# A change to a kernel

A Trainium2 kernel in raw Bass. Each change is traced through the code before it is run; then its result is given, and at the end why.

## The inputs

The reference program's inputs, by name, type and shape:

~~~text
L0_attn_a_x: float32 [4, 512, 128]
L0_attn_a_q_w: float32 [16, 64, 128]
L0_attn_a_q_b: float32 [16, 1, 64]
L0_attn_a_k_w: float32 [16, 64, 128]
L0_attn_a_k_b: float32 [16, 1, 64]
L0_attn_a_v_w: float32 [16, 64, 128]
L0_attn_a_v_b: float32 [16, 1, 64]
L0_attn_a_l_w: float32 [128, 1024]
L0_attn_a_l_b: float32 [1, 128]
L0_attn_b_w_attn: float32 [384, 128]
L0_attn_b_w_proj: float32 [128, 128]
L0_ffn_Wr: float32 [128, 16]
L0_ffn_Wg: float32 [16, 128, 64]
L0_ffn_Wu: float32 [16, 128, 64]
L0_ffn_Wd: float32 [16, 64, 128]
L0_ffn_Sg: float32 [128, 128]
L0_ffn_Su: float32 [128, 128]
L0_ffn_Sd: float32 [128, 128]
L1_attn_a_slope_rate: float32 [8, 1, 1]
L1_attn_a_qkvu_w: float32 [512, 128]
L1_attn_a_qkvu_b: float32 [512]
L1_attn_a_out_w: float32 [128, 128]
L1_attn_a_out_b: float32 [128]
L1_attn_a_theta: float32 [8, 1, 16]
L1_attn_b_w_norm_in: float32 [128]
L1_attn_b_w_norm_out: float32 [128]
L1_attn_b_router_w1: float32 [128, 64]
L1_attn_b_router_w2: float32 [64, 3]
L1_attn_b_router_b2: float32 [3]
L1_attn_b_ttt_w1: float32 [128, 32]
L1_attn_b_ttt_b1: float32 [32]
L1_attn_b_ttt_w2: float32 [32, 32]
L1_attn_b_ttt_b2: float32 [32]
L1_attn_b_lambdas: float32 [8]
L1_attn_b_slr_wq1: float32 [128, 32]
L1_attn_b_slr_wq2: float32 [128, 32]
L1_attn_b_slr_wk1: float32 [128, 32]
L1_attn_b_slr_wk2: float32 [128, 32]
L1_attn_b_slr_wv: float32 [128, 32]
L1_attn_b_slr_wo: float32 [32, 128]
L1_attn_b_slr_lam: float32 []
L1_attn_b_landmarks: float32 [64, 128]
L1_attn_b_mix_w: float32 [256, 128]
L1_attn_b_bus_compress: float32 [128, 128]
L1_attn_b_bus_expand: float32 [128, 128]
L1_attn_b_bus_publish: float32 [128, 128]
L1_ffn_W1: float32 [512, 128]
L1_ffn_b1: float32 [512]
L1_ffn_W2: float32 [128, 512]
L1_ffn_b2: float32 [128]
L2_attn_a_Wq: float32 [128, 128]
L2_attn_a_bq: float32 [128]
L2_attn_a_Wk: float32 [128, 128]
L2_attn_a_bk: float32 [128]
L2_attn_a_Wv: float32 [128, 128]
L2_attn_a_bv: float32 [128]
L2_attn_a_Wo: float32 [128, 128]
L2_attn_a_bo: float32 [128]
L2_attn_a_beta: float32 [1]
L2_attn_b_in_proj_w: float32 [512, 128]
L2_attn_b_conv_w: float32 [256, 4]
L2_attn_b_conv_b: float32 [256]
L2_attn_b_x_proj_w: float32 [96, 256]
L2_attn_b_dt_proj_w: float32 [256, 64]
L2_attn_b_dt_proj_b: float32 [256]
L2_attn_b_A_log: float32 [256, 16]
L2_attn_b_D: float32 [256]
L2_attn_b_out_proj_w: float32 [128, 256]
L2_ffn_gate_w: float32 [8, 128]
L2_ffn_gate_b: float32 [8]
L2_ffn_w1: float32 [8, 128, 176]
L2_ffn_b1: float32 [8, 176]
L2_ffn_w3: float32 [8, 128, 176]
L2_ffn_b3: float32 [8, 176]
L2_ffn_w2: float32 [8, 176, 128]
L2_ffn_b2: float32 [8, 128]
L2_ffn_sw1: float32 [128, 176]
L2_ffn_sb1: float32 [176]
L2_ffn_sw3: float32 [128, 176]
L2_ffn_sb3: float32 [176]
L2_ffn_sw2: float32 [176, 128]
L2_ffn_sb2: float32 [128]
L3_attn_a_qkv_w: float32 [128, 384]
L3_attn_a_qkv_b: float32 [384]
L3_attn_a_out_w: float32 [128, 128]
L3_attn_a_out_b: float32 [128]
L3_attn_b_in_proj_w: float32 [128, 512]
L3_attn_b_conv_w: float32 [256, 1, 4]
L3_attn_b_conv_b: float32 [256]
L3_attn_b_x_proj_w: float32 [256, 96]
L3_attn_b_dt_proj_w: float32 [64, 256]
L3_attn_b_dt_proj_b: float32 [256]
L3_attn_b_A_log: float32 [256, 16]
L3_attn_b_D_param: float32 [256]
L3_attn_b_out_proj_w: float32 [256, 128]
L3_ffn_wf: float32 [128, 128]
L3_ffn_uf: float32 [128, 128]
L3_ffn_bf: float32 [128]
L3_ffn_wi: float32 [128, 128]
L3_ffn_ui: float32 [128, 128]
L3_ffn_bi: float32 [128]
L3_ffn_wc: float32 [128, 128]
L3_ffn_uc: float32 [128, 128]
L3_ffn_bc: float32 [128]
L3_ffn_wo: float32 [128, 128]
L3_ffn_uo: float32 [128, 128]
L3_ffn_bo: float32 [128]
L3_ffn_in_c: float32 [128]
~~~

## The kernel

This version passes the check below. Parts that the changes do not touch are left out, as marked.

~~~python
from contextlib import ExitStack
import numpy as np
import concourse.bass as bass
from concourse import mybir
F32 = mybir.dt.float32
BF16 = mybir.dt.bfloat16
ALU = mybir.AluOpType
ACT = mybir.ActivationFunctionType
AX = mybir.AxisListType
B, S, D = 4, 512, 128
P = 128
TT = S // P
# ... lines 13 to 17 left out
        self.sem, self.per = sem, per
    def at(self, b, k):
        return b * self.per + k
class Layer:
    def __init__(self, nc, name, core, groups, **signals):
        self.nc, self.name, self.core = nc, name, core
# ... lines 24 to 34 left out
    def sb(self, key, shape, dt=F32):
        return self.ctx.enter_context(self.nc.sbuf_tensor(f"{self.name}_{key}", shape, dt))
    def ps(self, key, shape, dt=F32):
        return self.ctx.enter_context(self.nc.psum_tensor(f"{self.name}_{key}", shape, dt))
    def close(self):
        self.ctx.close()
        self.core.spent = self.sems
# ... lines 42 to 52 left out
    def w(self, group, name, lo=0, hi=None):
        at, rows, width = self.columns[group][name]
        hi = width if hi is None else hi
        return self.weights[group][0:rows, at + lo:at + hi]
    def all_rows(self, group, name):
        at, _, width = self.columns[group][name]
# ... lines 59 to 64 left out
    L = Layer(nc, name, core, [],
              centred=B,
              square=B,
              kept=B,
              var=B,
              eps=B,
# ... lines 71 to 83 left out
            def _(pe):
                for step in range(B + 3):
                    if step < B:
                        pe.matmul(banks[:, step, :], core.w("const", "centre"), core.x[:, step * S:(step + 1) * S],
                                  start=True, stop=True).then_inc(L["centred"].sem, 1)
                    b = step - 1
                    if 0 <= b < B:
                        pe.wait_ge(L["square"].sem, L["square"].at(0, b + 1))
                        for t in range(TT):
                            mm = pe.matmul(ps_var[:, b, t:t + 1], square[:, b, t * P:(t + 1) * P],
                                           core.w("const", "mean", 0, 1), start=True, stop=True)
                        mm.then_inc(L["var"].sem, 1)
                    b = step - 3
                    if b >= 0:
                        pe.wait_ge(L["diag"].sem, L["diag"].at(0, b + 1))
                        pe.wait_ge(L["kept"].sem, L["kept"].at(0, b + 1))
                        pe.matmul(banks[:, b, :], core.w("const", "ones"), diag[:, b, :, :], start=True, stop=True)\
                            .then_inc(L["spread"].sem, 1)
            @block.scalar
            def _(act):
                for b in range(B):
                    act.wait_ge(L["centred"].sem, L["centred"].at(0, b + 1))
                    act.activation(square[:, b, :], banks[:, b, :], ACT.Square).then_inc(L["square"].sem, 1)
# ... lines 107 to 127 left out
                        dve.wait_ge(L["spread"].sem, L["spread"].at(0, b + 1))
# ... lines 129 to 131 left out
            def _(pool):
                for b in range(B):
                    pool.wait_ge(L["eps"].sem, L["eps"].at(0, b + 1))
                    pool.tensor_tensor(small[:, 1, b, :], small[:, 0, b, :], core.w("const", "minus_half", 0, TT), ALU.pow)\
                        .then_inc(L["rstd"].sem, 1)
# ... lines 137 to 142 left out
        self.L, self.banks, self.steps, self.last = L, banks, steps, last
# ... lines 144 to 161 left out
        L, n = self.L, b - self.first
# ... lines 163 to 194 left out
        pool.tensor_tensor(self.small[:, 1, :], self.small[:, 0, :], self.L.core.w("const", "minus_half", 0, TT), ALU.pow)\
# ... lines 196 to 200 left out
        dve.tensor_tensor(self.diag_sb[:, :, :], self.L.core.w("const", "eye").unsqueeze(1).to_broadcast([P, TT, P]),
                          self.small[:, 1, :].unsqueeze(2).to_broadcast([P, TT, P]), ALU.mult)\
# ... lines 203 to 215 left out
HEADS, HD = 16, 64
def query_softmax_attention(nc, core, name, inner):
    PAIRS = HEADS // 2
# ... lines 219 to 221 left out
    L = Layer(nc, name, core, ["mha"], **NextNorm.SIGNALS,
              v_ps=2 * TT * B, v_sb=2 * TT * B, qk_ps=2 * GROUPS, qk_sb=2 * GROUPS,
              scores=STEPS, top=STEPS, shift=STEPS, probs=2 * STEPS, inverse=STEPS, vs=STEPS,
              ctx_ps=STEPS, ctx_sb=GROUPS, joined=GROUPS, done=GROUPS)
    with L.ctx:
        w = lambda n, lo, hi: core.w("mha", n, lo, hi)
        scale = float(HD) ** -0.5
# ... lines 229 to 389 left out
            def _(act):
                bias_qk(act, 0)
                exps(act, 0)
                exps(act, 1)
                bias_qk(act, 1)
                for p in range(SLOTS):
                    g, odd = divmod(p, 2)
                    if p + 1 < SLOTS:
                        exps(act, 2 * p + 2)
                        exps(act, 2 * p + 3)
                    if odd and g + 2 < GROUPS:
                        bias_qk(act, g + 2)
                    if finished(p, 3) is not None:
                        nx.square(act, finished(p, 3))
                if inner == B:
                    nx.square(act, B - 1)
# ... lines 406 to 444 left out
            def _(pool):
                for p in range(SLOTS):
                    scale_v(pool, 2 * p)
                    scale_v(pool, 2 * p + 1)
                    if finished(p, 5) is not None:
                        nx.rstd(pool, finished(p, 5))
                if inner == B:
                    nx.rstd(pool, B - 1)
# ... lines 453 to 455 left out
def routed_ffn(nc, core, name, group, E, routed, shared, gated, inner, last_in):
    NT = routed + shared
    N = B * NT
    PARTS = 3 * E
    NTOK = B * TT
    L = Layer(nc, name, core, [group], **NextNorm.SIGNALS, **NextNorm.LAST,
              logits=1, route=23, expd=1, turned=1, parts_in=1, weights=B, weights_in=B,
              up=N, first=N, product=N, silu=N, spread=B * routed, hidden=B * routed, down=N, added=B, cast=4, done=B)
    with L.ctx:
# ... lines 465 to 470 left out
        parts_wide = L.sb("parts", [P, NTOK, P], BF16)
        parts = parts_wide[:, :, 0:PARTS].rearrange("p t (a e) -> p t a e", e=E)
# ... lines 473 to 530 left out
                .then_inc(L["spread"].sem, 1)
# ... lines 532 to 585 left out
            dve.wait_ge(L["spread"].sem, L["spread"].at(0, routed_before(n) + 1))
# ... lines 587 to 698 left out
            def _(act):
                if last_in:
                    late.square(act, B - 1)
                for n in range(END):
                    if n < N:
                        factor(act, n)
                        if gated and n:
                            silu(act, n - 1)
                    elif gated and n == N:
                        silu(act, N - 1)
                    if n == 4:
                        act.wait_ge(L["route"].sem, L["route"].at(0, 2))
                        act.activation(e[:, :, :], e[:, :, :], ACT.Exp).then_inc(L["expd"].sem, 1)
                    if n == 11:
                        take_parts(act)
                    if gated and 12 <= n < 12 + B:
                        take_weights(act, n - 12)
                    if normed(n, 2) is not None:
                        nx.square(act, normed(n, 2))
                if inner == B:
                    nx.square(act, B - 1)
# ... lines 720 to 767 left out
            def _(pool):
                pool.tensor_copy(eye16[:, :], eye).then_inc(L["cast"].sem, 1)
                pool.memset(parts_wide[:, :, :], 0.0).then_inc(L["cast"].sem, 1)
                if last_in:
                    late.rstd(pool, B - 1)
                pool.memset(cw_rows[:, :], 0.0).then_inc(L["cast"].sem, 1)
                pool.tensor_copy(pick16[:, :], core.all_rows(group, "pick")).then_inc(L["cast"].sem, 1)
                for b in range(inner):
                    nx.rstd(pool, b)
    L.close()
KH, KHD = 16, 8
KJ, KG = 4, 4
# ... lines 780 to 790 left out
def keep_attention(nc, core, name, inner, last_in):
    ROUNDS = DROPPED // 8
    PAIRS = B * KJ * TT
    SLOTS = B * KT * TT
    L = Layer(nc, name, core, ["keep", "bitffn"], **NextNorm.SIGNALS, **NextNorm.LAST, eye16=1, later16=1, blank=3, rowsum=2, total=1, gamma=2, scaled=2, rounded=2, clipped=2, ones_first=1, ones_rows=2 * B - 1, v_one=1,
              front=2 * B, high=2 * B, rest=2 * B, mid=2 * B, low=2 * B, loaded=16 * 24 * B,
              s1=B * SPB, top1=B * SPB, exp1=B * KJ * 16, fold1=B * KJ, sum1=B * KJ * 2, total1=B * KJ * 2, inv1=B * KJ * TT, hits=B * KJ * TT,
              choice=2 * ROUNDS + 13, masked0=64, masked1=64, masked2=64, masked3=64,
              s2=SLOTS, top2=SLOTS, lower=4 * B * KT, rows=B * KT, q2=B * KT,
              st=2 * SLOTS, exp2=2 * SLOTS, av=PAIRS, c_sb=B * KJ, c_turn=B * KJ, c_inv=B * KJ, c_out=B * KJ,
              pv=B, v=B, o_turn=B, o_sb=B, projected=B, done=B)
    with L.ctx:
        w = lambda n, *a: core.w("keep", n, *a)
        scale = float(KHD) ** -0.5
        eye = core.w("const", "eye")
        eye16, later16 = L.sb("eye16", [P, P], BF16), L.sb("later16", [P, P], BF16)
        parts = L.sb("parts", [P, 2, 3, S], BF16)
# ... lines 808 to 816 left out
        low = L.sb("low", [P, 2, TT, P], BF16)
# ... lines 818 to 829 left out
        probs1, at = {}, 0
# ... lines 831 to 857 left out
                .then_inc(L["front"].sem, 1)
        def high_part(act, b, i):
            n = 2 * b + i
            act.wait_ge(L["front"].sem, L["front"].at(0, n + 1))
# ... lines 862 to 868 left out
                dve.wait_ge(L["low"].sem, L["low"].at(0, n - 1))
# ... lines 870 to 881 left out
                .then_inc(L["low"].sem, 1)
# ... lines 883 to 909 left out
            sync.wait_ge(L["low"].sem, L["low"].at(0, n + 1))
# ... lines 911 to 1024 left out
            dve.tensor_tensor_scan(cum, core.w("const", "ones_s", 0, OLD), eq, 0.0, ALU.mult, ALU.add)\
# ... lines 1026 to 1350 left out
                            pool.tensor_copy(stack[:, b, i, :, :].bitcast(F32), core.w("const", ("q_ones", "k_ones")[i])
                                             .unsqueeze(2).to_broadcast([P, KT, S // 2]))\
# ... lines 1353 to 1369 left out
            def _(sync):
                for b in range(B):
                    for i in range(2):
                        if b or i == 0:
                            load_stacks(sync, b, i)
                load_masks(sync)
    L.close()
LH, LHD = 8, 16
FG = 2
HG = LH // FG
LROWS = 32
def linear_attention(nc, core, name, inner, last_in):
    L = Layer(nc, name, core, ["light"], **NextNorm.SIGNALS, **NextNorm.LAST, masks=LH, growth=1, blank=2, angle=16, table=FG,
              proj=4 * B, feats=4 * B, rot=4 * B, pv=B, v=B, vpad=B, v_late=B, vw=B, pu=B, u=B,
              kturn=FG * B, ktok=FG * B, states=B, state=B,
              energy=FG * B, masked=LH * B, mixed=B, square=B, gated=B,
              var=B, eps=B, rstd=B, diag=B, spread=B, scaled=B, projected=B, done=B)
    with L.ctx:
# ... lines 1388 to 1398 left out
        state = L.sb("state", [P, 2, FG, TT, HG * LHD])
# ... lines 1400 to 1402 left out
        front = L.ps("front", [P, 2, S])
# ... lines 1404 to 1424 left out
                    pe.wait_ge(L["state"].sem, L["state"].at(0, b))
# ... lines 1426 to 1468 left out
            pe.wait_ge(L["state"].sem, L["state"].at(0, b + 1))
# ... lines 1470 to 1494 left out
                .then_inc(L["spread"].sem, 1)
# ... lines 1496 to 1526 left out
            dve.tensor_scalar(t0, core.w("const", "token"), w("theta", j, j + 1), None, ALU.mult)\
# ... lines 1528 to 1571 left out
                .then_inc(L["state"].sem, 1)
# ... lines 1573 to 1583 left out
            dve.wait_ge(L["spread"].sem, L["spread"].at(0, b))
# ... lines 1585 to 1587 left out
            dve.wait_ge(L["spread"].sem, L["spread"].at(0, b + 1))
# ... lines 1589 to 1720 left out
                        pool.tensor_tensor(sums[:, 1, :], sums[:, 0, :], core.w("const", "minus_half", 0, TT), ALU.pow)\
# ... lines 1722 to 1749 left out
    L = Layer(nc, name, core, ["bitffn"], **NextNorm.SIGNALS, **NextNorm.LAST, up=N, hidden=N, down=N, done=B)
# ... lines 1751 to 1777 left out
            def _(pe):
                if last_in:
                    late.centre(pe, B - 1)
                for n in range(END):
                    if n < N:
                        widen(pe, n)
                    if 0 <= n - 2 < N:
                        narrow(pe, n - 2)
                    if n == 2 and last_in:
                        late.var(pe, B - 1)
                    if n == 5 and last_in:
                        late.spread(pe, B - 1)
                    if normed(n, 3) is not None:
                        if last_in:
                            pe.wait_ge(L["in_xn"].sem, L["in_xn"].at(0, 1))
                        nx.centre(pe, normed(n, 3))
                    if normed(n, 5) is not None:
                        nx.var(pe, normed(n, 5))
                    if normed(n, 7) is not None:
                        nx.spread(pe, normed(n, 7))
            @block.scalar
            def _(act):
                if last_in:
                    late.square(act, B - 1)
                for n in range(END):
                    if n < N:
                        m = n % FT
                        act.wait_ge(L["up"].sem, L["up"].at(0, n + 1))
                        act.wait_ge(L["down"].sem, L["down"].at(0, max(n - 2, 0)))
                        act.activation(h[:, n % 3, :], up[:, n % 3, :], ACT.Relu, bias=b1[:, m:m + 1])\
                            .then_inc(L["hidden"].sem, 1)
                    if normed(n, 4) is not None:
                        nx.square(act, normed(n, 4))
            @block.vector
            def _(dve):
                if last_in:
                    late.keep(dve, B - 1)
                    late.eps(dve, B - 1)
                    late.diag(dve, B - 1)
                    late.scale(dve, B - 1)
                for n in range(END):
                    if normed(n, 2) is not None or n == N + 2 and inner < B:
                        b = (n - 2) // FT - 1
                        x = core.x[:, b * S:(b + 1) * S]
                        dve.wait_ge(L["down"].sem, L["down"].at(0, FT * (b + 1)))
                        dve.scalar_tensor_tensor(out=x, in0=out[:, b % 2, :], scalar=b2, in1=x, op0=ALU.add,
                                                 op1=ALU.add).then_inc(L["done"].sem, 1)
                    if normed(n, 8) is not None:
                        nx.scale(dve, normed(n, 8))
                    if normed(n, 4) is not None:
                        nx.keep(dve, normed(n, 4))
                    if normed(n, 6) is not None:
                        nx.eps(dve, normed(n, 6))
                        nx.diag(dve, normed(n, 6))
            @block.gpsimd
            def _(pool):
                if last_in:
                    late.rstd(pool, B - 1)
                for b in range(inner):
                    nx.rstd(pool, b)
# ... lines 1838 to 1841 left out
def landmark_layer(nc, core, name, inner, last_in):
    NU = B * TT
    L = Layer(nc, name, core, ["slr"], **NextNorm.SIGNALS, **NextNorm.LAST, lam=2, chain=3, chain_sb=3,
              sq=B, var=B, eps=B, rstd=B, diag=B, spread=B, xl=B, drive=B, ema=B, wide_q=B,
              q=B, q_sb=B, k=B, k_sb=B, v_ps=B, v_sb=B,
              hid=1, hid_sb=2, lscore=1, arc=8, lexp=1, wide=3, logit=1, router=7, rexp=1,
              scores=NU, highest=NU, top=NU, probs=2 * NU, ratio=2 * NU, mixp=NU, turn=NU, turn_sb=NU,
              averaged=B, inv=B, ctx=B, ctx_turn=B, ctx_sb=B, slr=B, joined=2 * B, mix=B, sq_out=B, mix_sb=B,
              var_out=B, eps_out=B, rstd_out=B, diag_out=B, spread_out=B, scaled=B, result=B, bus=B, bus_sb=B,
              done=B)
    with L.ctx:
# ... lines 1853 to 1877 left out
        drive = (joined, mix)
# ... lines 1879 to 2080 left out
        def scan(dve, b):
            dve.wait_ge(L["drive"].sem, L["drive"].at(0, b + 1))
            dve.tensor_tensor_scan(ema[:, b, :], lam_row[:, :], drive[b % 2][:, :], 0.0, ALU.mult, ALU.add)\
                .then_inc(L["ema"].sem, 1)
# ... lines 2085 to 2089 left out
        def widen(dve):
# ... lines 2091 to 2095 left out
            dve.tensor_tensor(wide[:, :, :], hid[:, 0, :].unsqueeze(2).to_broadcast([64, B, P]),
                              hid[:, 1, :].unsqueeze(2).to_broadcast([64, B, P]), ALU.mult).then_inc(L["wide"].sem, 1)
# ... lines 2098 to 2193 left out
        with nc.Block() as block:
# ... lines 2195 to 2306 left out
            def _(dve):
                dve.tensor_copy(lam_row[:, :], w("lam").to_broadcast([P, S])).then_inc(L["lam"].sem, 1)
# ... lines 2309 to 2378 left out
            def _(pool):
# ... lines 2380 to 2383 left out
                def widen_last(b):
                    pool.wait_ge(L["xl"].sem, L["xl"].at(0, b + 1))
                    pool.tensor_copy(qwide[:, b, :], xl[:, b, S - 1:S].to_broadcast([P, P])).then_inc(L["wide_q"].sem, 1)
# ... lines 2387 to 2407 left out
def pair_attention(nc, core, name, inner, last_in):
# ... lines 2409 to 2411 left out
    with L.ctx:
# ... lines 2413 to 2509 left out
        with nc.Block() as block:
# ... lines 2511 to 2534 left out
            def _(act):
                act.activation(col[:, 0, 2:3], w("beta"), ACT.Exp).then_inc(L["expb"].sem, 1)
                if last_in:
                    late.square(act, B - 1)
                for a in range(B + 2):
                    o = a - 1
                    if is_batch(a):
                        soften(act, a, k, "k", ps_k, "soft_k", 1)
                        take_v(act, a)
                        soften(act, a, q, "q", ps_q, "soft_q", 0)
                    if normed(o):
                        nx.square(act, o)
# ... lines 2547 to 2594 left out
            def _(pool):
                if last_in:
                    late.rstd(pool, B - 1)
                for b in range(inner):
                    nx.rstd(pool, b)
    L.close()
def cell(nc, core, name, last_in):
    L = Layer(nc, name, core, ["cell"], **NextNorm.LAST, start=1, gates=3 * B, opened=3 * B, kept=B, new=B, state=B,
              first=B, answer=B, answered=B, done=B)
    with L.ctx:
# ... lines 2605 to 2607 left out
        ps = L.ps("ps", [P, 2, 3, S])
        out = L.ps("out", [P, 2, S])
# ... lines 2610 to 2612 left out
        def from_input(pe, b):
# ... lines 2614 to 2617 left out
            for j, m in enumerate(("wf", "wi", "wc")):
                pe.matmul(ps[:, b % 2, j, :], w(m), xn(b), start=True, stop=False)
        def from_state(pe, b):
            pe.wait_ge(L["start"].sem, L["start"].at(0, 1))
            pe.wait_ge(L["state"].sem, L["state"].at(0, b))
            for j, m in enumerate(("uf", "ui", "uc")):
                pe.matmul(ps[:, b % 2, j, :], w(m), c[:, :], start=False, stop=True).then_inc(L["gates"].sem, 1)
# ... lines 2625 to 2629 left out
        def answer_state(pe, b):
            pe.wait_ge(L["state"].sem, L["state"].at(0, B))
            pe.matmul(out[:, b % 2, :], w("uo"), c[:, :], start=False, stop=True).then_inc(L["answer"].sem, 1)
        with nc.Block() as block:
# ... lines 2634 to 2657 left out
            def _(act):
                if last_in:
                    late.square(act, B - 1)
                for b in range(B):
                    for j, (to, fn, bias) in enumerate(((f, ACT.Sigmoid, "bf"), (i_, ACT.Sigmoid, "bi"),
                                                        (n_, ACT.Tanh, "bc"))):
                        act.wait_ge(L["gates"].sem, L["gates"].at(0, 3 * b + j + 1))
                        if j == 0:
                            act.wait_ge(L["kept"].sem, L["kept"].at(0, b))
                        if j == 1:
                            act.wait_ge(L["new"].sem, L["new"].at(0, b))
                        act.activation(to[:, :], ps[:, b % 2, j, :], fn, bias=w(bias)).then_inc(L["opened"].sem, 1)
                for b in range(B):
                    act.wait_ge(L["answer"].sem, L["answer"].at(0, b + 1))
                    act.wait_ge(L["done"].sem, L["done"].at(0, max(b - 1, 0)))
                    if b == 0:
                        act.wait_ge(L["state"].sem, L["state"].at(0, B))
                    act.activation(h[:, b % 2, :], out[:, b % 2, :], ACT.Tanh, bias=w("bo"))\
                        .then_inc(L["answered"].sem, 1)
            @block.vector
            def _(dve):
                dve.tensor_copy(c[:, :], w("in_c").to_broadcast([P, S])).then_inc(L["start"].sem, 1)
# ... lines 2680 to 2682 left out
                for b in range(B):
                    dve.wait_ge(L["opened"].sem, L["opened"].at(0, 3 * b + 1))
                    dve.wait_ge(L["start"].sem, L["start"].at(0, 1))
                    dve.wait_ge(L["state"].sem, L["state"].at(0, b))
# ... lines 2687 to 2691 left out
                    dve.tensor_tensor(c[:, :], ig[:, :], h[:, 0, :], ALU.add).then_inc(L["state"].sem, 1)
# ... lines 2693 to 2700 left out
            def _(pool):
                if last_in:
                    late.rstd(pool, B - 1)
    L.close()
DI, NS, CONV, RANK = 256, 16, 4, 64
CT = DI // P
def state_space(nc, core, name, g, inner, last_in):
    PAIRS = B * NS
    RING = 3
    L = Layer(nc, name, core, [g], **NextNorm.SIGNALS, **NextNorm.LAST, consts=1, a_exp=1, a_neg=1, taps=CT,
              skip_diag=CT,
# ... lines 2712 to 2719 stand in the diff
        w = lambda n, *at: core.w(g, n, *at)
        w_taps = L.sb("w_taps", [P, CONV, DI])
        skip_diag = L.sb("skip_diag", [P, CT, P])
        zs, delta = (L.sb(n, [P, 2, CT, S]) for n in ("zs", "delta"))
        u, du = (L.sb(n, [P, CT, S]) for n in ("u", "du"))
        low = L.sb("low", [P, S])
        rest = low[R:2 * R, :]
# ... lines 2727 to 2751 stand in the diff
                pe.wait_ge(L["soft_pos"].sem, L["soft_pos"].at(b, CT))
            if b == 1 and t == 0 and last_in:
# ... lines 2754 to 2762 left out
        def project_x(pe, b, t, taps):
            if taps[0] == 0 and b == 1 and t == 0:
                pe.wait_ge(L["soft_abs"].sem, L["soft_abs"].at(0, CT))
                pe.wait_ge(L["soft_pos"].sem, L["soft_pos"].at(0, CT))
# ... lines 2767 to 2772 left out
            ps = x_bank(b, t)
            for back in taps:
                mm = pe.matmul(ps[:, back:], w_taps[:, CONV - 1 - back, t * P:(t + 1) * P],
# ... lines 2776 to 2779 left out
        def project_low(pe, b):
# ... lines 2781 to 2784 left out
            mm.then_inc(L["low"].sem, 1)
        def project_delta(pe, b, t):
            pe.wait_ge(L["low_sb"].sem, L["low_sb"].at(b, 1))
            if b and t:
                pe.wait_ge(L["soft_abs"].sem, L["soft_abs"].at(b, t))
                pe.wait_ge(L["soft_pos"].sem, L["soft_pos"].at(b, t))
            pe.matmul(pre_bank(b, t), core.all_rows(g, "w_dt")[P - RANK:, t * P:(t + 1) * P], low[P - RANK:, :],
                      start=True, stop=True).then_inc(L["pre"].sem, 1)
        def project_out(pe, b):
            pe.wait_ge(L["gated"].sem, L["gated"].at(b, CT))
            if b + 2 < B:
                pe.wait_ge(L["soft_abs"].sem, L["soft_abs"].at(b + 2, CT))
                pe.wait_ge(L["soft_pos"].sem, L["soft_pos"].at(b + 2, CT))
            if b == B - 2:
                pe.wait_ge(L["nx_xn"].sem, L["nx_xn"].at(0, 1))
            if b == B - 1:
                pe.wait_ge(L["nx_xn"].sem, L["nx_xn"].at(0, B - 1))
# ... lines 2802 to 2822 stand in the diff
                pe.wait_ge(L["gated"].sem, L["gated"].at(b - 1, t + 1))
            else:
                pe.wait_ge(L["skip_diag"].sem, L["skip_diag"].at(0, t + 1))
            pe.matmul(py[:, t, :], skip_diag[:, t, :], u[:, t, :], start=True, stop=False, skip_group_check=True)
        def add_up(pe, k):
            pe.wait_ge(L["read"].sem, L["read"].at(0, k + 1))
            for t in range(CT):
                mm = pe.matmul(py[:, t, :], eye, read[:, k % 2, t, :], start=False, stop=k % NS == NS - 1,
                               skip_group_check=True)
            mm.then_inc(L["summed"].sem, 1)
        def between(pe, b, n):
            if b + 1 < B:
# ... lines 2835 to 2839 left out
                    project_delta(pe, b + 1, (n - 7) // 2)
                if n == 11 and b:
                    project_out(pe, b - 1)
                if b == 0 and last_in:
                    if n == 10:
                        late.centre(pe, B - 1)
                    if n == 11:
                        late.var(pe, B - 1)
                    if n == 13:
                        late.spread(pe, B - 1)
# ... lines 2850 to 2874 left out
        def raw_z(act, b, t):
# ... lines 2876 to 2878 left out
            act.activation(zs[:, b % 2, t, :], front[:, :], ACT.Copy).then_inc(L["zraw"].sem, 1)
        def raw_x(act, b):
            act.wait_ge(L["xps"].sem, L["xps"].at(b, 1))
            act.wait_ge(L["du"].sem, L["du"].at(b - 1, CT))
            act.wait_ge(L["summed"].sem, L["summed"].at(b - 1, 1))
            act.activation(u[:, 0, :], front[:, :], ACT.Identity, bias=w("conv_b", 0, 1)).then_inc(L["xraw"].sem, 1)
        def silu_z(act, b, t):
            if b:
                act.wait_ge(L["zraw"].sem, L["zraw"].at(b - 1, t + 1))
                act.activation(zs[:, b % 2, t, :], zs[:, b % 2, t, :], ACT.Silu).then_inc(L["zs"].sem, 1)
            else:
                act.wait_ge(L["zps"].sem, L["zps"].at(0, t + 1))
                act.activation(zs[:, 0, t, :], z_bank(0, t), ACT.Silu).then_inc(L["zs"].sem, 1)
        def silu_x(act, b, t):
            act.wait_ge(L["xps"].sem, L["xps"].at(b, t + 1))
            if b:
                act.wait_ge(L["du"].sem, L["du"].at(b - 1, CT))
                act.wait_ge(L["summed"].sem, L["summed"].at(b - 1, 1))
# ... lines 2897 to 2901 left out
        def magnitude(act, b, t):
            act.wait_ge(L["pre"].sem, L["pre"].at(b, t + 1))
            if b >= 2:
                act.wait_ge(L["decay"].sem, L["decay"].at(b - 1, 0))
            act.activation(delta[:, b % 2, t, :], pre_bank(b, t), ACT.Abs, bias=w("dt_b", t, t + 1))\
                .then_inc(L["soft_abs"].sem, 1)
        def positive_part(act, b, t):
            act.wait_ge(L["pre"].sem, L["pre"].at(b, t + 1))
            if b:
                act.wait_ge(L["delta"].sem, L["delta"].at(b - 1, t + 1))
            act.activation(positive[:, t, :], pre_bank(b, t), ACT.Relu, bias=w("dt_b", t, t + 1))\
                .then_inc(L["soft_pos"].sem, 1)
        def soft_exp(act, b, t):
            act.wait_ge(L["soft_abs"].sem, L["soft_abs"].at(b, t + 1))
            act.activation(delta[:, b % 2, t, :], delta[:, b % 2, t, :], ACT.Exp, scale=-1.0)\
                .then_inc(L["soft_exp"].sem, 1)
        def soft_log(act, b, t):
            act.wait_ge(L["soft_exp"].sem, L["soft_exp"].at(b, t + 1))
            act.activation(delta[:, b % 2, t, :], delta[:, b % 2, t, :], ACT.Ln, bias=1.0)\
                .then_inc(L["soft_log"].sem, 1)
        def copy_low(act, b):
            act.wait_ge(L["low"].sem, L["low"].at(b, 1))
# ... lines 2924 to 2950 stand in the diff
            dve.wait_ge(L["split"].sem, L["split"].at(b, 1))
            dve.tensor_tensor(rest[:, :], low[0:R, :], hi, ALU.subtract).then_inc(L["split"].sem, 1)
            dve.wait_ge(L["split"].sem, L["split"].at(b, 2))
            dve.tensor_copy(to[R:2 * R, :], rest[:, :]).then_inc(L["split"].sem, 1)
            dve.tensor_copy(mid[:, :], rest[:, :]).then_inc(L["split"].sem, 1)
            dve.wait_ge(L["split"].sem, L["split"].at(b, 4))
            dve.tensor_tensor(to[2 * R:3 * R, :], rest[:, :], mid[:, :], ALU.subtract).then_inc(L["split"].sem, 1)
        def add_positive(dve, b, t):
            dve.wait_ge(L["soft_log"].sem, L["soft_log"].at(b, t + 1))
# ... lines 2960 to 2975 stand in the diff
            dve.tensor_tensor(read[:, k % 2, :, :], state[:, k % 2, :, :],
                              pc[:, :].unsqueeze(1).to_broadcast([P, CT, S]), ALU.mult).then_inc(L["read"].sem, 1)
        def gate(dve, b):
            for t in range(CT):
                dve.wait_ge(L["summed"].sem, L["summed"].at(b, NS))
                dve.wait_ge(L["zs"].sem, L["zs"].at(b, t + 1))
                if b:
                    dve.wait_ge(L["projected"].sem, L["projected"].at(b - 1, 1))
                dve.tensor_tensor(y[:, t, :], py[:, t, :], zs[:, b % 2, t, :], ALU.mult).then_inc(L["gated"].sem, 1)
# ... lines 2985 to 2987 left out
        with nc.Block() as block:
            @block.tensor
            def _(pe):
# ... lines 2991 to 2994 left out
                    project_z(pe, 0, t)
                project_low(pe, 0)
# ... lines 2997 to 3006 stand in the diff
                    b, n = divmod(k, NS)
                    if k + 1 < PAIRS:
                        spread_c(pe, k + 1)
                    if b and n == 0:
# ... lines 3011 to 3018 stand in the diff
                    nx.centre(pe, B - 1)
                    nx.var(pe, B - 1)
                    nx.spread(pe, B - 1)
            @block.scalar
            def _(act):
# ... lines 3024 to 3029 left out
                    magnitude(act, 0, t)
                for t in range(CT):
# ... lines 3032 to 3047 stand in the diff
                    if ahead:
                        if n == 3:
# ... lines 3050 to 3074 left out
            def _(dve):
                for t in range(CT):
                    dve.tensor_tensor(w_taps[:, :, t * P:(t + 1) * P],
                                      w("w_in", t * P, (t + 1) * P).unsqueeze(1).to_broadcast([P, CONV, P]),
# ... lines 3079 to 3082 left out
                        .then_inc(L["skip_diag"].sem, 1)
                split_parts(dve, 0)
                for t in range(CT):
# ... lines 3086 to 3091 stand in the diff
                    add_positive(dve, 0, t)
                dve.wait_ge(L["delta"].sem, L["delta"].at(0, CT))
                dve.wait_ge(L["u"].sem, L["u"].at(0, CT))
# ... lines 3095 to 3102 stand in the diff
                        gate(dve, b - 1)
                    if b + 1 < B:
                        if n == 8:
# ... lines 3106 to 3142 left out
                read_out(dve, PAIRS - 1)
# ... lines 3144 to 3147 left out
                if inner == B:
                    nx.keep(dve, B - 1)
# ... lines 3150 to 3159 stand in the diff
                        for t in range(CT if b else 1):
                            pool.wait_ge(L["delta"].sem, L["delta"].at(b, t + 1))
                            pool.wait_ge(L["u"].sem, L["u"].at(b, t + 1))
                            pool.wait_ge(L["drive"].sem, L["drive"].at(b, 0))
# ... lines 3164 to 3174 stand in the diff
                    if b == B - 1 and n in (6, 12):
                        nx.rstd(pool, n // 6 - 1)
# ... lines 3177 to 3183 left out
VARIANTS = 4
def elu_attention(nc, core, name, inner, last_in):
    L = Layer(nc, name, core, ["elu"], **NextNorm.SIGNALS, **NextNorm.LAST, blank=3,
              pq=B, pk=B, relu=2 * B, expo=2 * B, feats=2 * B, variant=B, pv=B, v=B, kturn=B, ktok=B,
              states=B, state=(TT - 1) * B, energy=VARIANTS * B, masked=4 * VARIANTS * B, mixed=VARIANTS * B,
              c_sb=VARIANTS * B, c_turn=VARIANTS * B, norm=2 * VARIANTS * B, outs=VARIANTS * B,
              turned=B, outs_sb=B, projected=B, done=B)
    with L.ctx:
# ... lines 3192 to 3197 left out
        state = L.sb("state", [P, 2, TT - 1, VARIANTS, P])
# ... lines 3199 to 3202 left out
        front = L.ps("front", [P, 2, S])
        heads = L.ps("heads", [P, 4, S])
        pmix, last = L.ps("mix", [P, S]), L.ps("last", [P, S])
# ... lines 3206 to 3211 left out
        def project_q(pe, b):
            if b == B - 1 and last_in:
                pe.wait_ge(L["in_xn"].sem, L["in_xn"].at(0, 1))
            if b:
                pe.wait_ge(L["state"].sem, L["state"].at(0, (TT - 1) * b))
# ... lines 3217 to 3253 left out
        def mix(pe, b, j):
            n = VARIANTS * b + j
            if j == 0:
                pe.wait_ge(L["state"].sem, L["state"].at(0, (TT - 1) * (b + 1)))
            pe.wait_ge(L["masked"].sem, L["masked"].at(0, 4 * (n + 1)))
            pe.wait_ge(L["c_sb"].sem, L["c_sb"].at(0, n))
            for t in range(1, TT):
                pe.matmul(pmix[:, tok(t)], state[:, b % 2, t - 1, j, :], feats[:, b % 2, 0, tok(t)],
# ... lines 3262 to 3297 left out
        def expand(act, b, i):
# ... lines 3299 to 3304 left out
            act.activation(expo[:, i, :], front[:, i, :], ACT.Exp, bias=w(bias)).then_inc(L["expo"].sem, 1)
        def take_keys(act, b):
            act.wait_ge(L["kturn"].sem, L["kturn"].at(0, b + 1))
            act.wait_ge(L["states"].sem, L["states"].at(0, b))
            act.activation(ktok[:, :, :], front[:, 1, :].rearrange("p (t c) -> p t c", t=TT), ACT.Copy)\
                .then_inc(L["ktok"].sem, 1)
        def take_mix(act, b, j):
# ... lines 3312 to 3314 left out
            act.activation(c_sb[:, :], pmix[:, :], ACT.Copy).then_inc(L["c_sb"].sem, 1)
        def take_outs(act, b):
            act.wait_ge(L["turned"].sem, L["turned"].at(0, b + 1))
            act.wait_ge(L["projected"].sem, L["projected"].at(0, b))
            act.activation(outs_t[:, :], front[:, 1, :], ACT.Copy).then_inc(L["outs_sb"].sem, 1)
# ... lines 3320 to 3336 left out
        def take_states(dve, b):
            by_head = lambda m: m.rearrange("p (r j e) -> p r j e", r=4, j=VARIANTS)
            for t in range(1, TT):
# ... lines 3340 to 3343 left out
                dve.tensor_tensor(state[:, b % 2, t - 1, :, :].rearrange("p j (r w) -> p r j w", r=4)[:, :, :, 0:EW],
                                  by_head(front[:, 0, at:at + EH * EW]), by_head(core.w("const", "block16")),
                                  ALU.mult).then_inc(L["state"].sem, 1)
        def mask(dve, b, j):
            n = VARIANTS * b + j
            for r in range(4):
# ... lines 3350 to 3352 left out
                dve.tensor_tensor(energy[:, j % 2, r, :].rearrange("p (t c) -> p t c", t=TT),
                                  heads[:, r, :].rearrange("p (t c) -> p t c", t=TT),
                                  core.w("const", "upper").unsqueeze(1).to_broadcast([P, TT, P]), ALU.mult)\
# ... lines 3356 to 3379 left out
        with nc.Block() as block:
# ... lines 3381 to 3494 left out
            def _(pool):
                pool.memset(vaug[:, :, :, :, 0:EW], 1.0).then_inc(L["blank"].sem, 1)
                pool.memset(vaug[:, :, :, :, EW:EROWS], 0.0).then_inc(L["blank"].sem, 1)
                pool.memset(state[:, :, :, :, :], 0.0).then_inc(L["blank"].sem, 1)
                if last_in:
                    late.rstd(pool, B - 1)
                for a in range(B + 2):
                    o = a - 2
                    if is_batch(a):
                        pool.wait_ge(L["feats"].sem, L["feats"].at(0, 2 * a + 2))
                        if a >= 2:
                            pool.wait_ge(L["energy"].sem, L["energy"].at(0, VARIANTS * (a - 1)))
                        for j in range(VARIANTS):
                            made = pool.tensor_scalar(kvar[:, a % 2, j, :], feats[:, a % 2, 1, :],
                                                      core.w("const", "variant", j, j + 1), None, ALU.mult)
                        made.then_inc(L["variant"].sem, 1)
                    if normed(o):
                        nx.rstd(pool, o)
# ... lines 3513 to 3568 left out
            def _(sync):
                sync.dma_start(x[:, :], x_in).then_inc(landed["x"], 16)
                for g in order:
                    sync.dma_start(weights[g][:, :], groups_in[g]).then_inc(landed[g], 16)
                sync.wait_ge(landed["x"], 16)
                sync.wait_ge(landed["const"], 16)
# ... lines 3575 to 3583 left out
                    def _(sync):
                        for g in late:
                            sync.dma_start(weights[g][:, :], groups_in[g]).then_inc(landed[g], 16)
# ... lines 3587 to 3593 left out
            def _(sync):
                sync.dma_start(out, x[:, :]).then_inc(stored, 16)
                sync.wait_ge(stored, 16)
            @block.gpsimd
            def _(pool):
                core.clear_spent(nc)
# ... lines 3600 to 3718 left out
def pack(matrices):
    at, columns, parts = 0, {}, []
# ... lines 3721 to 3748 left out
~~~

## The check

Each version is built for the chip and then run in the instruction-level simulator with its race detector on. The run must end, and the outputs must be finite and agree with the reference within bounds. A version can fail by a data race, a semaphore race, a deadlock, NaN or inf, wrong values, a read of memory that it has not written, or a refusal by the build. The simulator fills memory that was never written with NaN and refuses most reads of bytes that still belong to an earlier tile.

## Change 1, to the kernel above

~~~diff
--- before.py
+++ after.py
@@ -2712,8 +2712,8 @@
               xps=CT, xraw=1, u=CT, zps=CT, zraw=CT, zs=CT,
               low=1, low_sb=1, split=5,
               pre=CT, soft_abs=CT, soft_exp=CT, soft_log=CT, soft_pos=CT, delta=CT, du=CT,
-              rows_b=NS, bsb=NS, rows_c=NS,
-              decay=2 * NS, drive=NS, state=2 * NS, read=NS, summed=NS,
+              rows_out=16, bsb=16 * (NS // 2), rows_c=NS, zeroed=1,
+              decay=2 * NS, drive=NS, state=NS, read=NS, summed=NS,
               gated=CT, projected=1, done=1)
     with L.ctx:
         R = 2 * NS
@@ -2727,25 +2727,26 @@
         mid_all = L.sb("mid", [2 * R, S], BF16)
         mid = mid_all[R:2 * R, :]
         parts = L.sb("parts", [3 * R, 2, S], BF16)
-        spread16 = L.sb("spread16", [3 * R, R, P], BF16)
+        spread16 = L.sb("spread16", [3 * R, NS, P], BF16)
+        scratch = nc.dram_tensor(f"{name}_rows", (B, NS * S), F32, kind="Internal").ap()
         a = L.sb("a", [P, CT, NS])
-        bsb = L.sb("bsb", [P, RING, S])
+        bsb = L.sb("bsb", [P, RING, 2, S])
         drive = L.sb("drive", [P, RING, CT, S])
         state, read = (L.sb(n, [P, 2, CT, S]) for n in ("state", "read"))
         y = L.sb("y", [P, CT, S])
         positive = L.sb("positive", [P, CT, S])
-        decay, py = L.ps("decay", [P, RING, S]), L.ps("py", [P, CT, S])
-        pc, pb, front = (L.ps(n, [P, S]) for n in ("pc", "pb", "front"))
+        decay, py = L.ps("decay", [P, 2, CT, S]), L.ps("py", [P, CT, S])
+        pc, front = (L.ps(n, [P, S]) for n in ("pc", "front"))
         kept, square = L.sb("kept", [P, 1, S]), L.sb("square", [P, S])
         nx = NextNorm(L, front[:, :], buffers=(kept, square, square[:, :].rearrange("p (t q) -> p t q", q=P)))
         late = NextNorm(L, front[:, :], last=True, shared=nx)
         eye = core.w("const", "eye")
         def x_bank(b, t):
-            return decay[:, 0, :] if b == 0 and t == 1 else front[:, :]
+            return decay[:, 0, 0, :] if b == 0 and t == 1 else front[:, :]
         def pre_bank(b, t):
-            return decay[:, 0, :] if b == 0 and t == 0 else front[:, :]
+            return decay[:, 0, 0, :] if b == 0 and t == 0 else front[:, :]
         def z_bank(b, t):
-            return front[:, :] if b else decay[:, 1 + t, :]
+            return front[:, :] if b else decay[:, 1, t, :]
         def project_z(pe, b, t):
             if b and t == 0:
                 pe.wait_ge(L["soft_abs"].sem, L["soft_abs"].at(b, CT))
@@ -2802,21 +2803,13 @@
             for t in range(CT):
                 mm = pe.matmul(front[:, :], w("w_out", t * P, (t + 1) * P), y[:, t, :], start=t == 0, stop=t == CT - 1)
             mm.then_inc(L["projected"].sem, 1)
-        def spread_b(pe, k):
-            b, n = divmod(k, NS)
-            if n == 0:
-                pe.wait_ge(L["split"].sem, L["split"].at(b, 5))
-            if k:
-                pe.wait_ge(L["bsb"].sem, L["bsb"].at(0, k))
-            pe.matmul(pb[:, :], spread16[:, n, :], parts[:, b % 2, :], start=True, stop=True)\
-                .then_inc(L["rows_b"].sem, 1)
         def spread_c(pe, k):
             b, n = divmod(k, NS)
             if n == 0:
                 pe.wait_ge(L["split"].sem, L["split"].at(b, 5))
             if k:
                 pe.wait_ge(L["read"].sem, L["read"].at(0, k))
-            pe.matmul(pc[:, :], spread16[:, NS + n, :], parts[:, b % 2, :], start=True, stop=True)\
+            pe.matmul(pc[:, :], spread16[:, n, :], parts[:, b % 2, :], start=True, stop=True)\
                 .then_inc(L["rows_c"].sem, 1)
         def add_skip(pe, b, t):
             if b:
@@ -2924,27 +2917,21 @@
             if b:
                 act.wait_ge(L["split"].sem, L["split"].at(b - 1, 5))
                 act.wait_ge(L["pre"].sem, L["pre"].at(b - 1, CT))
+                act.wait_ge(L["rows_out"].sem, L["rows_out"].at(b, 0))
             act.activation(low[:, :], front[:, :], ACT.Copy).then_inc(L["low_sb"].sem, 1)
-        def copy_b(act, k):
-            act.wait_ge(L["rows_b"].sem, L["rows_b"].at(0, k + 1))
-            if k >= RING:
-                act.wait_ge(L["drive"].sem, L["drive"].at(0, k - RING + 1))
-            act.activation(bsb[:, k % RING, :], pb[:, :], ACT.Copy).then_inc(L["bsb"].sem, 1)
         def decays(act, k, t):
             b, n = divmod(k, NS)
-            s = k * CT + t
             if n == 0:
                 act.wait_ge(L["delta"].sem, L["delta"].at(b, t + 1))
-            if s >= RING:
-                act.wait_ge(L["state"].sem, L["state"].at(0, s - RING + 1))
-            act.activation(decay[:, s % RING, :], delta[:, b % 2, t, :], ACT.Exp, scale=a[:, t, n:n + 1])\
+            if k >= 2:
+                act.wait_ge(L["state"].sem, L["state"].at(0, k - 1))
+            act.activation(decay[:, k % 2, t, 1:], delta[:, b % 2, t, 1:], ACT.Exp, scale=a[:, t, n:n + 1])\
                 .then_inc(L["decay"].sem, 1)
         def split_parts(dve, b):
             to, hi = parts[:, b % 2, :], parts[0:R, b % 2, :]
             dve.wait_ge(L["low_sb"].sem, L["low_sb"].at(b, 1))
             if b >= 2:
                 dve.wait_ge(L["rows_c"].sem, L["rows_c"].at(b - 1, 0))
-                dve.wait_ge(L["rows_b"].sem, L["rows_b"].at(b - 1, 0))
             if b:
                 dve.wait_ge(L["split"].sem, L["split"].at(b, 0))
             dve.tensor_copy(hi, low[0:R, :]).then_inc(L["split"].sem, 1)
@@ -2960,16 +2947,17 @@
             dve.wait_ge(L["soft_pos"].sem, L["soft_pos"].at(b, t + 1))
             dve.tensor_tensor(delta[:, b % 2, t, :], delta[:, b % 2, t, :], positive[:, t, :], ALU.add)\
                 .then_inc(L["delta"].sem, 1)
-        def scan(dve, k, t):
-            s = k * CT + t
-            dve.wait_ge(L["decay"].sem, L["decay"].at(0, s + 1))
+        def scan(dve, k):
+            dve.wait_ge(L["decay"].sem, L["decay"].at(0, CT * (k + 1)))
             dve.wait_ge(L["drive"].sem, L["drive"].at(0, k + 1))
             if k >= 2:
                 dve.wait_ge(L["read"].sem, L["read"].at(0, k - 1))
-            dve.tensor_tensor_scan(state[:, k % 2, t, :], decay[:, s % RING, :], drive[:, k % RING, t, :], 0.0,
+            dve.tensor_tensor_scan(state[:, k % 2, :, :].rearrange("p t s -> p (t s)"),
+                                   decay[:, k % 2, :, :].rearrange("p t s -> p (t s)"),
+                                   drive[:, k % RING, :, :].rearrange("p t s -> p (t s)"), 0.0,
                                    ALU.mult, ALU.add).then_inc(L["state"].sem, 1)
         def read_out(dve, k):
-            dve.wait_ge(L["state"].sem, L["state"].at(0, CT * (k + 1)))
+            dve.wait_ge(L["state"].sem, L["state"].at(0, k + 1))
             dve.wait_ge(L["rows_c"].sem, L["rows_c"].at(0, k + 1))
             if k >= 2:
                 dve.wait_ge(L["summed"].sem, L["summed"].at(0, k - 1))
@@ -2997,10 +2985,7 @@
                 for t in range(CT):
                     project_delta(pe, 0, t)
                 pe.wait_ge(L["consts"].sem, L["consts"].at(0, 1))
-                spread_b(pe, 0)
                 spread_c(pe, 0)
-                for k in range(1, 4):
-                    spread_b(pe, k)
                 for t in range(CT):
                     add_skip(pe, 0, t)
                 for k in range(PAIRS):
@@ -3011,8 +2996,6 @@
                         for t in range(CT):
                             add_skip(pe, b, t)
                     add_up(pe, k)
-                    if k + 4 < PAIRS:
-                        spread_b(pe, k + 4)
                     between(pe, b, n)
                 project_out(pe, B - 1)
                 if inner == B:
@@ -3032,16 +3015,14 @@
                     soft_exp(act, 0, t)
                 act.activation(a[:, :, :], w("a_log").rearrange("p (t n) -> p t n", t=CT), ACT.Exp)\
                     .then_inc(L["a_exp"].sem, 1)
-                copy_b(act, 0)
                 for t in range(CT):
                     soft_log(act, 0, t)
                 act.wait_ge(L["a_neg"].sem, L["a_neg"].at(0, 1))
+                act.wait_ge(L["zeroed"].sem, L["zeroed"].at(0, 1))
                 for k in range(PAIRS):
                     b, n = divmod(k, NS)
                     ahead = b + 1 < B
                     decays(act, k, 0)
-                    if k + 1 < PAIRS:
-                        copy_b(act, k + 1)
                     decays(act, k, 1)
                     if n in (1, 2) and b:
                         raw_z(act, b, n - 1)
@@ -3086,6 +3067,9 @@
                     dve.wait_ge(L["soft_abs"].sem, L["soft_abs"].at(0, t + 1))
                     dve.tensor_scalar(positive[:, t, :], pre_bank(0, t), w("dt_b", t, t + 1), 0.0, ALU.add, ALU.max)\
                         .then_inc(L["soft_pos"].sem, 1)
+                dve.wait_ge(L["zs"].sem, L["zs"].at(0, CT))
+                dve.wait_ge(L["soft_pos"].sem, L["soft_pos"].at(0, CT))
+                dve.memset(decay[:, :, :, 0:1], 0.0).then_inc(L["zeroed"].sem, 1)
                 dve.wait_ge(L["a_exp"].sem, L["a_exp"].at(0, 1))
                 dve.tensor_scalar(a[:, :, :], a[:, :, :], -1.0, None, ALU.mult).then_inc(L["a_neg"].sem, 1)
                 for t in range(CT):
@@ -3095,8 +3079,7 @@
                 dve.tensor_tensor(du[:, 1, :], delta[:, 0, 1, :], u[:, 1, :], ALU.mult).then_inc(L["du"].sem, 1)
                 for k in range(PAIRS):
                     b, n = divmod(k, NS)
-                    for t in range(CT):
-                        scan(dve, k, t)
+                    scan(dve, k)
                     if k:
                         read_out(dve, k - 1)
                     if b and n == 1:
@@ -3150,10 +3133,23 @@
                     nx.eps(dve, B - 1)
                     nx.diag(dve, B - 1)
                     nx.scale(dve, B - 1)
+            @block.sync
+            def _(sync):
+                for b in range(B):
+                    sync.wait_ge(L["low_sb"].sem, L["low_sb"].at(b, 1))
+                    sync.dma_start(scratch[b].rearrange("(n s) -> n s", s=S), low[0:NS, :]).then_inc(L["rows_out"].sem, 16)
+                    sync.wait_ge(L["rows_out"].sem, L["rows_out"].at(b, 16))
+                    for h in range(NS // 2):
+                        j = b * NS // 2 + h
+                        if j >= RING:
+                            sync.wait_ge(L["drive"].sem, L["drive"].at(0, 2 * (j - RING + 1)))
+                        sync.dma_start(bsb[:, j % RING, :, :].rearrange("p i s -> p (i s)"),
+                                       scratch[b, 2 * h * S:2 * (h + 1) * S].unsqueeze(0).to_broadcast([P, 2 * S]))\
+                            .then_inc(L["bsb"].sem, 16)
             @block.gpsimd
             def _(pool):
-                pool.tensor_copy(spread16[:, :, :], core.w("const", "spread").unsqueeze(2)
-                                 .to_broadcast([3 * R, R, P])).then_inc(L["consts"].sem, 1)
+                pool.tensor_copy(spread16[:, :, :], core.w("const", "spread")[:, NS:].unsqueeze(2)
+                                 .to_broadcast([3 * R, NS, P])).then_inc(L["consts"].sem, 1)
                 for k in range(PAIRS):
                     b, n = divmod(k, NS)
                     if n == 0:
@@ -3164,11 +3160,11 @@
                             pool.tensor_tensor(du[:, t, :], delta[:, b % 2, t, :], u[:, t, :], ALU.mult)\
                                 .then_inc(L["du"].sem, 1)
                         pool.wait_ge(L["du"].sem, L["du"].at(b, CT))
-                    pool.wait_ge(L["bsb"].sem, L["bsb"].at(0, k + 1))
+                    pool.wait_ge(L["bsb"].sem, L["bsb"].at(0, 16 * (k // 2 + 1)))
                     if k >= RING:
-                        pool.wait_ge(L["state"].sem, L["state"].at(0, CT * (k - RING + 1)))
+                        pool.wait_ge(L["state"].sem, L["state"].at(0, k - RING + 1))
                     pool.tensor_tensor(drive[:, k % RING, :, :], du[:, :, :],
-                                       bsb[:, k % RING, :].unsqueeze(1).to_broadcast([P, CT, S]), ALU.mult)\
+                                       bsb[:, k // 2 % RING, k % 2, :].unsqueeze(1).to_broadcast([P, CT, S]), ALU.mult)\
                         .then_inc(L["drive"].sem, 1)
                     if k == 15 and last_in:
                         late.rstd(pool, B - 1)
~~~

### Trace

1. Hunks in order.
- Signals: `rows_b` goes; `rows_out=16`, `bsb=16*(NS//2)` and `zeroed=1` come; `state` drops from 2*NS to NS per batch.
- Buffers: `spread16` is halved, DRAM `scratch` is new, `bsb` is [P,3,2,S], PSUM `decay` is [P,2,CT,S], and `pb` goes. The x, pre and z banks are renamed.
- PE: `spread_b` goes; `spread_c` indexes `n`.
- ACT: `copy_b` goes; `copy_low` waits on `rows_out`; `decays` write columns 1 onward in slot k%2 and wait on `state`; `zeroed` is awaited.
- DVE: `split_parts` loses its `rows_b` wait; one scan runs per k; `read_out` counts k+1; column 0 is set to zero.
- Sync: a new body stores B rows and loads broadcast pairs.
- Pool: `spread16` comes from columns NS onward; the `bsb` and `state` waits and the `bsb` index change.

2. PSUM space. Before: decay 3, py 2, pc, pb and front 3, which is 8 banks. After: decay 4, py 2, pc and front 2, again 8. Each S=512 fp32 row is one 2 KiB bank. In SBUF, `bsb` grows from 6144 to 12288 bytes and `spread16` shrinks from 32*128*2=8192 to 4096, a net 2048 bytes. The total cannot be formed from the printed lines.

3. Are the early banks safe? `x_bank(0,1)` and `pre_bank(0,0)` both name `decay[:,0,0,:]`, as they both named bank 0 before. The z banks are `decay[:,1,0]` and `decay[:,1,1]`. The memset waits for `zs` at CT, so ACT has read both z banks, and for `soft_pos` at CT. Each `soft_pos` follows a wait on `soft_abs` t+1, so both readers of the pre bank have finished. No engine is left in those four banks. ACT holds its first decay behind `zeroed`. ACT and DVE therefore do not meet there.

4. Can `zeroed` block? DVE waits on `zs`, which ACT produces. The start of the ACT body is left out, but the old decays overwrote z banks 1 and 2 at k=0 with no `zs` wait, so the z reads precede the loop. ACT does not need `zeroed` before that loop. No cycle appears.

5. Scan arithmetic. The flattened operand is [P,1024]. Element 512 is column 0 of t=1, where decay is 0, so the result is 0*previous+drive, equal to a start from 0.0. Element 0 gives 0*0.0+drive. Later writes by `decays` use `1:`, and later x, pre and z use `front`, so the zero columns survive all 64 trips. The read crosses two PSUM banks; the Trainium skill's advanced-details page states that trn2 can read several banks in one instruction. There is one PSUM input and one SBUF input, which is legal.

6. Ring counts for scan. At k=0 and 1 there is no reuse. At k=2, ACT waits `state` 1, so scan(0) has released slot 0. At k=63 it waits 62, so scan(61) has finished with slot 1. The scan waits `decay` 2(k+1): 2, 4, ..., 128. Drive slot k%3 waits `state` k-2: 1 at k=3, 61 at k=63. `state[k%2]` waits `read` k-1. `read_out` waits `state` k+1. ACT writes bank pair k%2 while DVE reads the other pair, so no bank is shared.

7. Is the B data right? B occupies rows 0 to 15 of `low`. The store waits `low_sb` at (b,1) and writes 16*512 elements to `scratch[b]`. DVE later overwrites only rows 32 to 63 through `rest`, which the store does not read. `copy_low(b)` waits `rows_out` at 16*b, so the earlier store has read its rows. The loads follow `rows_out` at 16*b+16, so DRAM is written before it is read. Load h takes elements 1024h to 1024h+1023, rows 2h and 2h+1; pool picks `k % 2`. The values match. C now uses `spread` columns 16 to 31 under index n, also the correct rows.

8. Slot reuse of `bsb`. j=0,1,2 issue without a drive wait. j=3 waits `drive` 2, so drives 0 and 1 have consumed slot 0. j=7 waits 10, and j=31 waits 58, so drives 56 and 57 have consumed j=28. Reuse is closed, and progress is possible: drives 0 to 5 need only j=0 to 2.

9. Does a pool wait identify the load it needs? The load ends with `.then_inc(L["bsb"].sem, 16)`, and pool waits `16 * (k // 2 + 1)`. At k=0 the wait is 16. Between issuing j=0, 1 and 2, sync waits for nothing about `bsb`; after `rows_out` reaches 16 all three are outstanding together on a single semaphore. Each load of 128 partitions spreads over 16 DMA engines, each posting +1.

The Trainium skill's DMA page says that completion is not FIFO per issuing engine, and that two DMAs in flight sharing one semaphore let a wait pass on the later one's increments. Thus value 16 may be, say, 12 from j=0 and 4 from j=1. Pool then reads `bsb[:,0,0,:]` while some partitions have not landed.

10. Does another wait order them? At b=0 `sync.wait_ge(L["rows_out"]...)` orders only the store. The first drive wait is at j=3, and concerns consumption of j=0 while j=1 and j=2 may still fly. In the middle, j=10 waits `drive` 16, which says pool consumed j=7; j=8, 9 and 10 can be in flight together, and pool's wait for j=8 is 144, with the same ambiguity. At the end j=31 waits 58, while j=29 and 30 may be outstanding; the final wait, 512, is unambiguous. No printed line closes it.

11. Remaining removals. The `rows_b` wait in `split_parts` protected `parts` against PE readers that no longer exist; `rows_c` at (b-1,0) still covers the C readers. The `bsb` waits in `spread_b` protected only `pb`. `spread_c` keeps its `consts` wait at the first use and its `read` wait for `pc`. `rows_out` needs no split: the next store follows a full wait on the previous one.

12. Weighing. Banks, arithmetic, ring depths and DRAM ordering close. The fault that remains is the `bsb` semaphore: the wait for 16 at k=0 can be met by increments of different loads. Its consequence would be an unordered read of `bsb`, but the ambiguous wait is the direct fault and is met first. A simulator whose checker credits loads of one queue in order would let it through. The forecast is a semaphore race at pool's first `bsb` wait.

Verdict before the run: it fails with a semaphore race (chance of passing: 27 in 100).

### Result

The version failed with a semaphore race.

~~~text
SemaphoreRace: Pool (I-17914) waits for semaphore $163 l10_bsb >= 16, which can be met by SP (I-17835) (incremented it to 16) and also by SP (I-17837) (incremented it to 48): on hardware the wait may pass after either.
~~~

## Trying a fix

Step 9 found this fault. Pool's wait is `l10_bsb >= 16`, for load j=0; SP I-17835 reaches 16, and SP I-17837 reaches 48, which matches j=2. Each load must follow the full count of all earlier loads, so the repair goes before its issue.

~~~diff
--- before.py
+++ after.py
@@ -3142,4 +3142,6 @@
                     for h in range(NS // 2):
                         j = b * NS // 2 + h
+                        if j:
+                            sync.wait_ge(L["bsb"].sem, L["bsb"].at(0, 16 * j))
                         if j >= RING:
                             sync.wait_ge(L["drive"].sem, L["drive"].at(0, 2 * (j - RING + 1)))
~~~

Load j starts only after `bsb` reaches 16*j, so its increments come after all those counted by any wait for 16*j or less, from 16 to 512. No buffer or total changes. Sync waits only for loads already issued, so no cycle is added; loads j to j+2 no longer overlap, but slots still run ahead of pool. `rows_out` already has a full wait. The remaining risk is a second fault in left-out lines. Chance of passing: 86 in 100.

The patched version failed with a data race.

~~~text
PsumBankConflict: PSUM bank conflict (core 0): Activation READ(l10_front) and the earlier PE WRITE(l10_front) both use PSUM bank 7, partitions 0-31, and nothing orders them: the earlier instruction is PE instruction #4142 and engine Activation is only synchronized with PE instructions through #4138. Two engines may not access one 2048-byte PSUM bank within the same 32-partition quadrant at the same time, reads included and whether or not their bytes overlap (here partitions 0-127 on PE and 0-127 on Activation): the bank is one single-ported RAM per partition and the hardware does not arbitrate. On trn2 the NEFF runs to completion and NRT reports TRAINIUM_NC_ERROR_TYPE_PSUM_COLLISION (NRT_EXEC_COMPLETED_WITH_ERR, code 1004), a colliding read can return corrupted data and a colliding Activation or DVE write is mostly dropped; measured for every pairing of a PE write, an Activation read or write and a DVE read or write in one block, clean across quadrants and across banks. Order the two with a semaphore wait, or put them on different banks. (neuron-cc's scheduler fences such pairs, in a
~~~

### A second try, on top of the first

The first fault is gone; one it hid shows. Activation reads `front` while PE's write #4142 is unordered with it; Activation has seen PE only through #4138. Removing `spread_b(pe, k + 4)` likely set it off. That call waited for `bsb` k+4, so for `copy_b(k+3)` in ACT trip k+2, and hence for every ACT trip through k+1, before `between(k)` wrote `front`. Now `add_up(k)` waits for `read` k+1; `read_out(k)` follows `scan(k+1)`, which needs only ACT's decays of trip k+1, not the reads after them. Which norm or projection made #4142 rests on left-out lines. The repair must restore that order for every `between`: the first decay of trip k+2 brings `decay` to 2(k+2)+1, after all of trip k+1.

~~~diff
--- before.py
+++ after.py
@@ -2997,4 +2997,6 @@
                             add_skip(pe, b, t)
                     add_up(pe, k)
+                    if k + 4 < PAIRS:
+                        pe.wait_ge(L["decay"].sem, L["decay"].at(0, CT * (k + 2) + 1))
                     between(pe, b, n)
                 project_out(pe, B - 1)
~~~

The wait restores the lost ACT order before each front write, with the old bound k+4 < 64; its highest count is 123 of 128, all from ACT in order. It should not deadlock: decay k+2 needs scan(k), which the old chain also needed before this point. No space changes. The risk is that #4142 depended on the opposite order, PE before ACT through `rows_b`, or that another left-out access to `front` lost its order. Chance of passing: 80 in 100.

The patched version passed the check.

The patched version passed, but was not run on a chip. Both hunks stand together, and loads to different slots no longer overlap. "Each load must follow the full count of all earlier loads" is too strong: one semaphore per slot would do. "for every `between`" is false: k=60 to 63 get no wait, as they had none from `spread_b` before the change. The `decay` wait orders PE more than one `front` conflict needs. Its cause and place guess at left-out lines; the pass does not show which write #4142 was.

## Why change 1 failed

For the loads, the deciding rule is on the Trainium skill's DMA page: a DMA posts up to sixteen separate +1s, completion is not FIFO per issuing engine, and where two DMAs in flight share one semaphore, a wait for the first one's count can pass before the first has landed. Before the change no DMA filled `bsb`; ACT's `copy_b` did, with increments in order. By that page a chip would be harmed too: Pool could multiply by rows that have not landed.

The runs showed a second fault. The Trainium skill's PSUM page says that two engines may not access one bank and quadrant at once, reads included. Through k=59 the `bsb` wait in `spread_b(pe, k + 4)` had kept PE's `between(k)` behind ACT's trips through k+1. That losing it exposed this pair is inferred.

The trace in hindsight. The forecast was right. Step 9 decided it, and step 10 showed that no printed wait closes it.

Step 4 is false where it says "the old decays overwrote z banks 1 and 2 at k=0". With `s = k * CT + t` and `s % RING`, k=0 wrote banks 0 and 1; bank 2 came at k=1. Its claim about ACT order also rests on left-out lines.

Step 11 says the `bsb` waits "protected only `pb`". At k=10, for instance, the old `spread_b(14)` also waited for `copy_b(13)`, holding PE behind ACT. The run of the first try stopped at an unordered pair on `front`, and the patched version, which puts a `decay` wait before `between`, passed. Which pair it was rests on left-out lines. Step 12 is false too where it says that the banks close and that the `bsb` semaphore is the fault that remains: the pair on `front` was open as well.

To carry over. When DMAs share one semaphore and a wait counts only some of them, check whether a later DMA can be issued before the counted ones have all landed. When a block is removed, check what else its waits ordered between the two engines.
